# A change to a kernel

A Trainium2 kernel in raw Bass. Each change is traced through the code before it is run; then its result is given, and at the end why.

## The inputs

From the reference program:

~~~python
kernel_name = 'mk_dlrm_tower_d1_rec_r8_8b07ad'
~~~

The reference program's inputs, by name, type and shape:

~~~text
dense_ctx: float32 [2048, 16]
ids: int32 [2048, 39]
tbl_0: float32 [12500, 16]
tbl_1: float32 [1250, 16]
tbl_2: float32 [125000, 16]
tbl_3: float32 [1000, 16]
tbl_4: float32 [125000, 16]
tbl_5: float32 [12500, 16]
tbl_6: float32 [12500, 16]
tbl_7: float32 [1250, 16]
tbl_8: float32 [1250, 16]
tbl_9: float32 [1000, 16]
tbl_10: float32 [1000, 16]
tbl_11: float32 [1000, 16]
tbl_12: float32 [1000, 16]
tbl_13: float32 [1250, 16]
tbl_14: float32 [1250, 16]
tbl_15: float32 [1000, 16]
tbl_16: float32 [125000, 16]
tbl_17: float32 [12500, 16]
tbl_18: float32 [1250, 16]
tbl_19: float32 [1250, 16]
tbl_20: float32 [12500, 16]
tbl_21: float32 [125000, 16]
tbl_22: float32 [125000, 16]
tbl_23: float32 [1000, 16]
tbl_24: float32 [1250, 16]
tbl_25: float32 [1000, 16]
tbl_26: float32 [1000, 16]
tbl_27: float32 [1000, 16]
tbl_28: float32 [1000, 16]
tbl_29: float32 [12500, 16]
tbl_30: float32 [12500, 16]
tbl_31: float32 [1000, 16]
tbl_32: float32 [1000, 16]
tbl_33: float32 [12500, 16]
tbl_34: float32 [125000, 16]
tbl_35: float32 [125000, 16]
tbl_36: float32 [1250, 16]
tbl_37: float32 [1000, 16]
tbl_38: float32 [125000, 16]
W_top1: float32 [272, 512]
b_top1: float32 [512]
W_top2: float32 [512, 256]
b_top2: float32 [256]
W_top3: float32 [256, 1]
L0_rec_w0: float32 [39, 39, 128]
L0_rec_w1: float32 [39, 64, 128]
L0_rec_w2: float32 [39, 64, 128]
L0_rec_b0: float32 [128]
L0_rec_b1: float32 [128]
L0_rec_b2: float32 [128]
~~~

## The kernel

This version passes the check below. Parts that the changes do not touch are left out, as marked.

~~~python
import concourse.bass as bass
from concourse import mybir
from contextlib import ExitStack
F32 = mybir.dt.float32
I32 = mybir.dt.int32
F32R = mybir.dt.float32r
ALU = mybir.AluOpType
ACT = mybir.ActivationFunctionType
AXIS = mybir.AxisListType
B, F, D, P = 2048, 39, 16, 128
S = 128
HALF = S // 2
GROUPS = B // P
CHUNKS = 4
CB = P // CHUNKS
N = CB * D
DIAG = 3
T0 = 7
R0 = DIAG * F
R0_LAST = 2 * F
TX = 20
WRAP = 20
COLS = B * D
QUAD = 4
RING = 4
SL0, SLX = -(-T0 // QUAD), TX // QUAD
SLC = SL0 + 2 * SLX
L0_FIRST = range(0, T0, QUAD)
FIRST_TILE = (0, 4, 16, 8, 12)
V, G = "VectorE", "GpSimd"
SPLITS = {0: [(0, 0, 4, V)],
          1: [(0, 0, 2, V), (1, 0, 2, G), (1, 2, 2, V), (2, 0, 2, V), (2, 3, 1, G), (3, 0, 2, G),
              (4, 0, 2, G)],
          2: [(0, 0, 2, G), (1, 0, 2, G), (2, 0, 2, G), (2, 3, 1, V), (3, 0, 2, G), (3, 2, 2, V),
              (4, 0, 2, G)]}
EARLY = {1: 5, 2: 4}
SPLITS_C = sum(len(SPLITS[n]) for n in SPLITS)
def lows(n, engine):
    return sum(who == engine for _, _, _, who in SPLITS[n])
LOWS_C = {who: sum(lows(n, who) for n in SPLITS) for who in (V, G)}
assert lows(0, G) == 0
GATHERS_AHEAD = 31
GATHERS_AT = [(range(31, F), (1, 1, 1, 5, 0)), (range(0, 10), (1, 1, 1, 5, 2)),
              (range(10, 20), (1, 1, 1, 5, 2)), (range(20, 31), (1, 1, 1, 5, 3))]
NO_GATHERS = (range(0), (0, 0, 0, 0, 0))
assert all(len(fields) == sum(at) for fields, at in GATHERS_AT)
PARTS = 6
PLACES, tile = {}, 0
for n in (1, 0, 2):
    PLACES[n] = []
    for _, _, m, _ in SPLITS[n]:
        PLACES[n].append(tile % PARTS)
        tile += m if m > 1 else 0
assert all(place + m <= PARTS for n in SPLITS for (_, _, m, _), place in zip(SPLITS[n], PLACES[n]))
SPLIT_TILES = {n: [(FIRST_TILE if n else L0_FIRST)[k] + at + i
                   for k, at, m, _ in SPLITS[n] for i in range(m) if m > 1] for n in SPLITS}
PLAIN_TILES = {n: [t for t in range(TX - 1 if n else T0) if t not in SPLIT_TILES[n]] for n in SPLITS}
W_ORDER = (1, 2, 0)
W_SPLITS = {n: len(SPLIT_TILES[n]) + (n > 0) for n in SPLITS}
X0_DIAG_DMAS, X0_PAIRS_DMAS, ST_DMAS = 2 * DIAG, 3, 4
RAW_DMAS, WEIGHT_DMAS, TOP_DMAS = 2, 3, 10
H1, H2, DENSE = 512, 256, 16
DENSE_ROWS = 2 * 32 + DENSE
BT2, WT3 = 3 + H1 // P, 3 + (H1 + H2) // P
COLUMNS = WT3 + H2 // P
NB = 512
assert CB < NB < B and len(SPLITS[0]) == 1
def top_order():
    steps = []
    for n in range(B // NB + 1):
        if n < B // NB:
            steps += [("h1", n, m) for m in range(H1 // P)]
        if n > 0:
            steps += [("h2", n - 1, m) for m in range(H2 // P)] + [("y", n - 1, 0)]
    return steps
TOP_ORDER = top_order()
TOP_STEPS = len(TOP_ORDER)
def last_h1(n):
    return TOP_ORDER.index(("h1", n, H1 // P - 1)) + 1
def build(nc, tables, ids, dense_t, w0f, w0s, w1, w2, small, wt1, wt1c, wt2, out):
    xt = nc.dram_tensor("x0_transposed", [F + WRAP, COLS], F32, kind="Internal").ap()
    sums = nc.dram_tensor("sums", [2, P, B], F32, kind="Internal").ap()
    ctx = ExitStack()
    with ctx:
        def sb(name, shape, dt=F32):
            return ctx.enter_context(nc.sbuf_tensor(name, shape, dt))
        def ps(name):
            return ctx.enter_context(nc.psum_tensor(name, [P, N], F32))
        def sem(name):
            return ctx.enter_context(nc.semaphore(name))
        x0_pairs = [sb(f"x0_pairs{i}", [P, TX, N]) for i in range(2)]
        x0_diag = sb("x0_diag", [P, T0 + 1, N])
        prod = sb("prod", [P, RING, QUAD, N])
        hi_parts = sb("hi_parts", [P, PARTS, N], F32R)
        lo_parts = sb("lo_parts", [P, PARTS, N], F32R)
        half_parts = sb("half_parts", [P, N], F32R)
        logit01 = sb("logit01", [P, NB])
        logit2 = sb("logit2", [P, NB])
        idx = sb("idx", [P, F], I32)
# ... lines 100 to 108 left out
        def early_part(first, tiles):
            return x0_pairs[1][:, first:first + 4, :].rearrange("p a n -> p (a n)")[:, 0:tiles * S]
        w0_raw, w0_swapped = early_part(0, T0)[0:R0], early_part(4, T0)[0:R0]
        w_raw = [w0_raw[:, 0:W_SPLITS[0] * S], early_part(8, W_SPLITS[1]), early_part(12, W_SPLITS[2])]
        def top_part(first, n):
            return x0_pairs[0][:, first:first + n, :].rearrange("p a n -> p (a n)")
# ... lines 115 to 122 left out
        dense_parts = hi_parts[0:DENSE_ROWS, 0:B // N].rearrange("p t n -> p (t n)")
        wt1c_parts = half_parts[0:DENSE_ROWS]
        z = [ps("z0"), ps("z1"), ps("z2")]
        turned = [ps("turned0"), ps("turned1")]
        direct01 = ps("direct01")
        xk1, xk2 = ps("xk1"), ps("xk2")
        top = [z[0], z[1], direct01, xk1, xk2, z[2]]
        swapped_in = sem("swapped_in")
        raw_in = sem("raw_in")
        w0_summed = sem("w0_summed")
# ... lines 133 to 135 left out
        top_weights_in = sem("top_weights_in")
        ident_zero = sem("ident_zero")
        ident_ready = sem("ident_ready")
        idx_in = sem("idx_in")
        waits_held = sem("waits_held")
        gathered = sem("gathered")
        turned_ready = sem("turned_ready")
        stage_ready = sem("stage_ready")
        xt_stored = sem("xt_stored")
        x0_diag_in = sem("x0_diag_in")
        x0_pairs_in = [sem(f"x0_pairs_in{i}") for i in range(2)]
        prod_ready = sem("prod_ready")
        hi_ready = sem("hi_ready")
        lo_ready = {V: sem("lo_vector_ready"), G: sem("lo_gpsimd_ready")}
        slot_free = sem("slot_free")
        xk_ready = [sem("xk1_ready"), sem("xk2_ready")]
        direct01_ready = sem("direct01_ready")
# ... lines 153 to 160 left out
        top_hi_ready = sem("top_hi_ready")
        top_lo_ready = sem("top_lo_ready")
        y_stored = sem("y_stored")
        def low_part(engine, layer, pos, at, m, place, done):
            held, rows = prod[:, pos % RING], P if layer else R0
            if m == 1:
                engine.tensor_tensor(half_parts[0:HALF], held[0:HALF, at, :],
                                     half_parts[0:HALF].bitcast(F32),
                                     ALU.subtract).then_inc(done, 1)
            else:
                engine.tensor_tensor(lo_parts[0:rows, place:place + m, :], held[0:rows, at:at + m, :],
                                     hi_parts[0:rows, place:place + m, :].bitcast(F32),
                                     ALU.subtract).then_inc(done, 1)
        def diag_band(engine, chunk, i):
            rows = slice(i * F, (i + 1) * F)
            shifted = bass.AP(tensor=chunk.tensor, offset=chunk[i:i + F].offset,
                              ap=[[COLS, F], [DIAG * COLS, T0], [1, N]])
            engine.dma_start(x0_diag[rows, 0:T0, :], shifted).then_inc(x0_diag_in, 16)
            engine.dma_start(x0_diag[rows, T0, :], chunk[0:F]).then_inc(x0_diag_in, 16)
        def pairs_half(engine, chunk, c, half):
            src = chunk[half:half + F - 1].rearrange("(t two) n -> t two n", two=2)[:, 0, :]
            engine.dma_start(x0_pairs[c % 2][half * HALF:(half + 1) * HALF, 0:TX - 1, :],
                             src.partition_broadcast(HALF)).then_inc(x0_pairs_in[c % 2], 16)
        block = ctx.enter_context(nc.Block())
        @block.sync
        def _(sp):
            sp.dma_start(w0_swapped, w0s).then_inc(swapped_in, 16)
            sp.dma_start(w0_raw, w0f).then_inc(swapped_in, 16)
            plain = [len(PLAIN_TILES[n]) for n in (1, 2)]
            for raw, w, first in zip(w_raw[1:], (w1, w2), plain):
                sp.dma_start(raw.rearrange("p (t s) -> p t s", s=S), w[:, first:]).then_inc(raw_in, 16)
            loads = [(w_plain[1][:], w1[:, 0:plain[0]]), (w_plain[2][:], w2[:, 0:plain[1]]),
                     (columns[:], small)]
# ... lines 194 to 198 left out
            def ahead(value):
                return value if isinstance(value, int) else sp.snap(value)
            def store_group(bt):
                first = ahead(bt * (P * D))
                sp.wait_ge(stage_ready, 2 * (bt + 1))
                cols = xt[:, bass.ds(first, P * D)].rearrange(
                    "f (c e n) -> f c e n", c=CHUNKS, e=2)
                for half in range(2):
                    src = stage[half:2 * F:2].rearrange("p c d b -> p c (d b)")
                    sp.dma_start(cols[0:F, :, half, :], src).then_inc(xt_stored, 16)
                    sp.dma_start(cols[F:F + WRAP, :, half, :], src[0:WRAP]).then_inc(xt_stored, 16)
            def load_chunk(bt, c):
# ... lines 211 to 221 left out
                chunk = xt[:, bass.ds(first, N)]
                for i in range(DIAG - 1):
                    diag_band(sp, chunk, i)
                if not (isinstance(bt, int) and bt == c == 0):
                    sp.wait_ge(prod_ready, slots)
                pairs_half(sp, chunk, c, 0)
                src = chunk[F - 1:F].rearrange("o n -> (o n)")
                sp.dma_start(x0_pairs[c % 2][:, TX - 1, :], src.partition_broadcast(P)
                             ).then_inc(x0_pairs_in[c % 2], 16)
            def store_window(which, bt):
                window, stored = ((window01, window01_stored), (window2, window2_stored))[which]
                cols = sums[which, :, bass.ds(ahead(bt * P), P)]
                sp.dma_start(cols, window).then_inc(stored, 16)
            def load_top():
                sp.wait_ge(prod_ready, (GROUPS * CHUNKS - 1) * SLC + SL0 + 1)
                sp.wait_ge(window01_stored, 16 * GROUPS)
                sp.wait_ge(window2_stored, 16 * GROUPS)
# ... lines 239 to 253 left out
            def group(bt, last):
                for c in range(CHUNKS):
                    if c == 0:
                        sp.wait_ge(summed01, bt * CHUNKS + 1)
                        store_window(0, bt)
                    if c == 1:
                        sp.wait_ge(summed2, bt * CHUNKS + 2)
                        store_window(1, bt)
                    if c == 2 and not last:
                        store_group(bt + 1)
                    if c < CHUNKS - 1:
                        load_chunk(bt, c + 1)
                    elif not last:
                        load_chunk(bt + 1, 0)
                    else:
                        load_top()
# ... lines 270 to 277 left out
        def _(pool):
            nc.gpsimd.memset(ident[:], 0.0).then_inc(ident_zero, 1)
            pool.wait_ge(ident_zero, 1)
            nc.gpsimd.affine_select(out=ident[:], in_=ident[:], compare_op=ALU.not_equal, fill=1.0,
                                    base=0, pattern=[[-1, P]], channel_multiplier=1
                                    ).then_inc(ident_ready, 1)
            def load_indices(bt):
                pool.dma_start(idx[:], ids[bass.ds(bt * P, P), :]).then_inc(idx_in, 16)
            def start_group(bt, first):
                pool.wait_ge(idx_in, 16 * (bt + 1))
                if not first:
                    pool.wait_ge(turned_ready, 2 * bt)
                    pool.sem_inc(waits_held, 1)
            def gather(fields):
                for f in fields:
                    nc.gpsimd.indirect_dma_start(
                        out=emb[:, f * D:(f + 1) * D], out_offset=None, in_=tables[f],
                        in_offset=bass.IndirectOffsetOnAxis(ap=idx[:, f:f + 1], axis=0),
                    ).then_inc(gathered, 16)
            def lows_of(n, chunk, done, split, pos, gathers):
                for i, (k, at, m, who) in enumerate(SPLITS[n]):
                    if who == G:
                        pool.wait_ge(hi_ready, split + i + 1)
                        if done > 0:
                            pool.wait_ge(lo_ready[G], chunk * LOWS_C[G] + done)
                        low_part(nc.gpsimd, n, pos + k, at, m, PLACES[n][i], lo_ready[G])
                        done += 1
                        gather(next(gathers, []))
                return done
            def group(bt, fields_at):
                for c in range(CHUNKS):
                    chunk = bt * CHUNKS + c
                    fields, counts = fields_at[c]
                    ends = [sum(counts[:i + 1]) for i in range(len(counts))]
                    gathers = iter([fields[end - count:end] for end, count in zip(ends, counts)])
                    if c == 1 and len(fields):
                        pool.wait_ge(gathered, 16 * (bt + 2) * F)
                        pool.sem_inc(waits_held, 1)
                        load_indices(bt + 2)
                        start_group(bt + 2, False)
                    split, pos = len(SPLITS[0]) + chunk * SPLITS_C, SL0 + c * SLC
                    done = lows_of(1, chunk, 0, split, pos, gathers)
                    split, pos = split + len(SPLITS[1]), pos + SLX
                    if not (isinstance(bt, int) and bt == GROUPS - 1 and c == CHUNKS - 1):
                        split, pos = split + len(SPLITS[0]), pos + SL0
                    lows_of(2, chunk, done, split, pos, iter([]))
                    gather(next(gathers))
            load_indices(0)
            start_group(0, True)
            gather(range(F))
            pool.wait_ge(gathered, 16 * F)
            load_indices(1)
            start_group(1, False)
            gather(range(0, GATHERS_AHEAD))
            with pool.Fori(0, GROUPS - 2) as bt:
                group(bt, GATHERS_AT)
            group(GROUPS - 2, GATHERS_AT[:1] + [NO_GATHERS] * (CHUNKS - 1))
            group(GROUPS - 1, [NO_GATHERS] * CHUNKS)
        @block.vector
        def _(dve):
            dve.sem_inc(slot_free, RING)
            nc.vector.memset(window01, 0.0).then_inc(summed01, 1)
            nc.vector.memset(window2, 0.0).then_inc(windows_zero, 1)
            dve.wait_ge(swapped_in, 32)
            split = W_SPLITS[0] * S
            nc.vector.tensor_tensor(w_raw[0], w_raw[0], w0_swapped[:, 0:split], ALU.add
                                    ).then_inc(w0_summed, 1)
            nc.vector.tensor_tensor(w_plain[0][0:R0].rearrange("p t s -> p (t s)"), w0_raw[:, split:],
                                    w0_swapped[:, split:], ALU.add).then_inc(w0_summed, 1)
            for i, n in enumerate(W_ORDER):
                rows = w_raw[n].shape[0]
                dve.wait_ge(w_hi_ready, i + 1)
                nc.vector.tensor_tensor(w_lo[n][0:rows].rearrange("p t s -> p (t s)"), w_raw[n],
                                        w_hi[n][0:rows].bitcast(F32).rearrange("p t s -> p (t s)"),
                                        ALU.subtract).then_inc(w_split, 1)
            def product(slot, pos, a, xk):
                rows, n = a.shape[0], a.shape[1]
                dve.wait_ge(slot_free, slot + 1)
                nc.vector.tensor_tensor(prod[0:rows, pos % RING, 0:n, :], a,
                                        xk.unsqueeze(1).broadcast_to([rows, n, N]),
                                        ALU.mult).then_inc(prod_ready, 1)
            def subtract(late, split):
                for n, pos, place, k, at, m, who in late:
                    if who == V:
                        dve.wait_ge(hi_ready, split + 1)
                        low_part(nc.vector, n, pos + k, at, m, place, lo_ready[V])
                    split += 1
                return split
            def splits_of(n, pos, slot):
                return [(n, pos, place, *s) for s, place in zip(SPLITS[n], PLACES[n]) if s[0] == slot]
            def products(n, copies, xk, slot, pos, late, split):
                first_tile, rows, tiles = (FIRST_TILE, P, TX) if n else (L0_FIRST, R0, T0)
                for k, first in enumerate(first_tile):
                    product(slot + k, pos + k, copies[0:rows, first:min(first + QUAD, tiles), :],
                            xk[0:rows])
                    split = subtract(late, split)
                    late = splits_of(n, pos, k)
                return late, split
            def sum01(bt, c):
                dve.wait_ge(direct01_ready, 2 * (bt * CHUNKS + c) + 2)
                if c == 0:
                    dve.wait_ge(window01_stored, 16 * (bt + 1))
                nc.vector.tensor_reduce(window01[:, c * CB:(c + 1) * CB],
                                        direct01[:].rearrange("p (d b) -> p b d", b=CB),
                                        AXIS.X, ALU.add).then_inc(summed01, 1)
            def sum2(bt, c):
                dve.wait_ge(direct2_ready, bt * CHUNKS + c + 1)
                if c == 1:
                    dve.wait_ge(window2_stored, 16 * (bt + 1))
                at = (c + CHUNKS - 1) % CHUNKS * CB
                nc.vector.tensor_reduce(window2[:, at:at + CB],
                                        z[2][:].rearrange("p (d b) -> p b d", b=CB),
                                        AXIS.X, ALU.add).then_inc(summed2, 1)
            dve.wait_ge(x0_diag_in, 16 * X0_DIAG_DMAS)
            late, split = products(0, x0_diag, x0_diag[:, T0, :], 0, 0, [], 0)
            subtract(late, split)
            nc.vector.memset(z[2][:], 0.0).then_inc(summed2, 1)
            def group(bt, last):
                for c in range(CHUNKS):
                    chunk = bt * CHUNKS + c
                    slot, pos = SL0 + chunk * SLC, SL0 + c * SLC
                    split = len(SPLITS[0]) + chunk * SPLITS_C
                    copies = x0_pairs[c % 2]
                    dve.wait_ge(x0_pairs_in[c % 2],
                                16 * X0_PAIRS_DMAS * (bt * (CHUNKS // 2) + c // 2 + 1))
                    dve.wait_ge(xk_ready[0], chunk + 1)
                    late, split = products(1, copies, xk1, slot, pos, [], split)
                    slot, pos = slot + SLX, pos + SLX
                    if not (last and c == CHUNKS - 1):
                        dve.wait_ge(x0_diag_in, 16 * X0_DIAG_DMAS * (chunk + 2))
                        late, split = products(0, x0_diag, x0_diag[:, T0, :], slot, pos,
                                                     late, split)
                        slot, pos = slot + SL0, pos + SL0
                    split = subtract(late, split)
                    sum2(bt, c)
                    dve.wait_ge(xk_ready[1], chunk + 1)
                    late = []
                    for k in range(SLX):
                        product(slot + k, pos + k, copies[:, FIRST_TILE[k]:FIRST_TILE[k] + QUAD, :],
                                xk2[:])
                        if k == 1:
                            sum01(bt, c)
                        split = subtract(late, split)
                        late = splits_of(2, pos, k)
                    split = subtract(late, split)
            with dve.Fori(0, GROUPS - 1) as bt:
                group(bt, False)
            group(GROUPS - 1, True)
            dve.wait_ge(top_hi_ready, 1)
            rows = slice(DENSE_ROWS - DENSE, DENSE_ROWS)
            nc.vector.tensor_tensor(wt1c_parts[rows], wt1c_sb[rows], wt1c_parts[rows].bitcast(F32),
                                    ALU.subtract).then_inc(top_lo_ready, 1)
            for n in range(B // NB):
                if n == 1:
                    sum2(GROUPS, 0)
                dve.wait_ge(top_hi_ready, n + 2)
                rows, cols = slice(32, 64), slice(n * NB, (n + 1) * NB)
                nc.vector.tensor_tensor(dense_parts[rows, cols], dense_sb[rows, cols],
                                        dense_parts[rows, cols].bitcast(F32),
                                        ALU.subtract).then_inc(top_lo_ready, 1)
        @block.scalar
        def _(act):
            def fill_stage(bt):
                if not (isinstance(bt, int) and bt == 0):
                    act.wait_ge(xt_stored, 16 * ST_DMAS * bt)
                for q in range(2):
                    act.wait_ge(turned_ready, 2 * bt + q + 1)
                    nc.scalar.copy(stage[0:2 * F, :, 4 * q:4 * q + 4, :].rearrange("p c d b -> p d c b"),
                                   turned[q][0:2 * F].rearrange("p (d c b) -> p d c b", d=4, c=CHUNKS)
                                   ).then_inc(stage_ready, 1)
            def round_splits(n, some, slot, pos, used_by):
                rows = P if n else R0
                for (k, at, m, _), place in list(zip(SPLITS[n], PLACES[n]))[some]:
                    act.wait_ge(prod_ready, slot + k + 1)
                    held = prod[0:rows, (pos + k) % RING]
                    if m == 1:
                        nc.scalar.copy(half_parts[:], held[:, at, :]).then_inc(hi_ready, 1)
                    else:
                        act.wait_ge(slot_free, RING + used_by[place + m - 1] + 1)
                        nc.scalar.copy(hi_parts[0:rows, place:place + m, :], held[:, at:at + m, :]
                                       ).then_inc(hi_ready, 1)
                        used_by.update({place + i: slot + k for i in range(m)})
            def hand_on(layer, xk, b, slots):
                act.wait_ge(slot_free, RING + slots)
                nc.scalar.activation(xk[0:HALF], z[layer][0:HALF], ACT.Relu, bias=b[0:HALF])
                nc.scalar.activation(xk[HALF:P], z[layer][0:HALF], ACT.Relu, bias=b[0:HALF]
                                     ).then_inc(xk_ready[layer], 1)
            def chunk_columns(bt, c):
                first = bt * (P * D) + c * N
                return xt[:, bass.ds(first if isinstance(bt, int) else act.snap(first), N)]
            def load_last_band(bt, c):
                if c == 0:
                    act.wait_ge(xt_stored, 16 * ST_DMAS * (bt + 1))
                act.wait_ge(summed2, bt * CHUNKS + c)
                diag_band(nc.scalar, chunk_columns(bt, c), DIAG - 1)
            def load_second_half(bt, c):
                if c == 0:
                    act.wait_ge(xt_stored, 16 * ST_DMAS * (bt + 1))
                pairs_half(nc.scalar, chunk_columns(bt, c), c, 1)
            def direct_0():
                nc.scalar.activation(direct01[HALF:P], z[0][HALF:P], ACT.Relu, bias=b0_sb[HALF:P]
                                     ).then_inc(direct01_ready, 1)
            def direct_2(chunk, slots):
                act.wait_ge(slot_free, RING + slots)
                act.wait_ge(summed2, chunk + 1)
                nc.scalar.activation(z[2][:], z[2][:], ACT.Relu, bias=b2_sb
                                     ).then_inc(direct2_ready, 1)
            act.wait_ge(raw_in, 16 * RAW_DMAS)
            for n in W_ORDER:
                if n == 0:
                    act.wait_ge(w0_summed, 1)
                nc.scalar.copy(w_hi[n][0:w_raw[n].shape[0]].rearrange("p t s -> p (t s)"), w_raw[n]
                               ).then_inc(w_hi_ready, 1)
            act.wait_ge(weights_in, 16 * WEIGHT_DMAS)
            fill_stage(0)
            act.wait_ge(xt_stored, 16 * ST_DMAS)
            act.wait_ge(w0_summed, 2)
            act.wait_ge(w_split, 3)
            diag_band(nc.scalar, chunk_columns(0, 0), DIAG - 1)
            pairs_half(nc.scalar, chunk_columns(0, 0), 0, 1)
            assert len(SPLITS[0]) == 1
            (k, at, m, _), = SPLITS[0]
            act.wait_ge(prod_ready, k + 1)
            nc.scalar.copy(hi_parts[0:R0, 0:m, :], prod[0:R0, k, at:at + m, :]).then_inc(hi_ready, 1)
            hand_on(0, xk1, b0_sb, SL0)
            direct_0()
            load_last_band(0, 1)
            def group(bt, last):
                before = SL0 + bt * CHUNKS * SLC
                used_by = {place + i: before - SLX + k for (k, _, m, _), place
                           in zip(SPLITS[2], PLACES[2]) if m > 1 for i in range(m)}
                for c in range(CHUNKS):
                    chunk = bt * CHUNKS + c
                    slot, pos = SL0 + chunk * SLC, SL0 + c * SLC
                    act.wait_ge(prod_ready, slot + 1)
                    if c < CHUNKS - 1:
                        load_second_half(bt, c + 1)
                    elif not last:
                        load_second_half(bt + 1, 0)
                    round_splits(1, slice(0, EARLY[1]), slot, pos, used_by)
                    direct_2(chunk, slot)
                    round_splits(1, slice(EARLY[1], None), slot, pos, used_by)
                    slot, pos = slot + SLX, pos + SLX
                    if not (last and c == CHUNKS - 1):
                        round_splits(0, slice(0, None), slot, pos, used_by)
                    hand_on(1, xk2, b1_sb, slot)
                    nc.scalar.activation(direct01[0:HALF], z[1][HALF:P], ACT.Relu, bias=b1_sb[HALF:P]
                                         ).then_inc(direct01_ready, 1)
                    if c + 2 < CHUNKS:
                        load_last_band(bt, c + 2)
                    elif not last:
                        load_last_band(bt + 1, c + 2 - CHUNKS)
                    if c == 1 and not last:
                        fill_stage(bt + 1)
                    if last and c == CHUNKS - 1:
                        round_splits(2, slice(0, None), slot, pos, used_by)
                    else:
                        slot, pos = slot + SL0, pos + SL0
                        round_splits(2, slice(0, EARLY[2]), slot, pos, used_by)
                        hand_on(0, xk1, b0_sb, slot)
                        act.wait_ge(summed01, chunk + 2)
                        direct_0()
                        round_splits(2, slice(EARLY[2], None), slot, pos, used_by)
            with act.Fori(0, GROUPS - 1) as bt:
                group(bt, False)
            group(GROUPS - 1, True)
            act.wait_ge(top_weights_in, 16 * TOP_DMAS)
            act.wait_ge(slot_free, RING + SLC * CHUNKS * GROUPS)
            nc.scalar.copy(wt1c_parts, wt1c_sb).then_inc(top_hi_ready, 1)
            for n in range(B // NB):
                cols = slice(n * NB, (n + 1) * NB)
                nc.scalar.copy(dense_parts[:, cols], dense_sb[:, cols]).then_inc(top_hi_ready, 1)
                if n == 0:
                    direct_2(GROUPS * CHUNKS, SLC * CHUNKS * GROUPS)
# ... lines 552 to 563 left out
        def _(pe):
            def transpose_group(bt):
                pe.wait_ge(gathered, 16 * F * (bt + 1))
                if not (isinstance(bt, int) and bt == 0):
                    pe.wait_ge(stage_ready, 2 * bt)
                for d in range(D // 2):
                    ins = nc.tensor.transpose(turned[d // 4][0:2 * F, d % 4 * P:(d % 4 + 1) * P],
                                              emb[:, d:F * D:D // 2], ident[:])
                    if d % 4 == 3:
                        ins.then_inc(turned_ready, 1)
            def plain_part(n, t, i, held, first, last):
                rows = P if n else R0_LAST if t + i == T0 - 1 else R0
                w = w_plain[n][0:rows, PLAIN_TILES[n].index(t + i), :]
                return nc.tensor.matmul(z[n][:], w, held[0:rows, i, :], start=first, stop=last)
# ... lines 578 to 596 left out
            def layer(n, slot, pos, lows):
                first_tile = FIRST_TILE if n else L0_FIRST
                last_slot = len(first_tile) - 1
                for k, t in enumerate(first_tile):
                    held = prod[:, (pos + k) % RING]
                    here = [s for s in zip(SPLITS[n], PLACES[n]) if s[0][0] == k]
                    places = range(QUAD if n else min(QUAD, T0 - t))
                    plain = [i for i in places
                             if not any(at <= i < at + m for (_, at, m, _), _ in here)]
                    pe.wait_ge(prod_ready, slot + k + 1)
                    for i in plain:
                        ins = plain_part(n, t, i, held, k == 0 and i == plain[0],
                                         k == last_slot and not here and i == plain[-1])
                    for i, (s, place) in enumerate(here):
                        ins = split_part(n, t, s, place, lows, False,
                                         k == last_slot and i == len(here) - 1)
                        lows[s[3]] = lows[s[3]] + 1
                    ins.then_inc(slot_free, 1)
            def layer0(slot, pos, lows):
                pe.wait_ge(prod_ready, slot + SL0)
                held = prod[:, (pos + SL0 - 1) % RING]
                t = L0_FIRST[SL0 - 1]
                for i in range(T0 - t):
                    plain_part(0, t, i, held, i == 0, False)
                s, = SPLITS[0]
                split_part(0, 0, s, PLACES[0][0], lows, False, True).then_inc(slot_free, SL0)
                lows[s[3]] = lows[s[3]] + 1
# ... lines 624 to 629 left out
            def group(bt, last):
                for c in range(CHUNKS):
                    chunk = bt * CHUNKS + c
                    slot, pos = SL0 + chunk * SLC, SL0 + c * SLC
                    lows = {V: len(SPLITS[0]) + chunk * LOWS_C[V], G: chunk * LOWS_C[G]}
                    if c == 1 and not last:
                        transpose_group(bt + 1)
                    pe.wait_ge(direct01_ready, 2 * chunk + 1)
                    layer(1, slot, pos, lows)
                    slot, pos = slot + SLX, pos + SLX
                    if not (last and c == CHUNKS - 1):
                        layer0(slot, pos, lows)
                        slot, pos = slot + SL0, pos + SL0
                    pe.wait_ge(summed2, chunk + 2)
                    layer(2, slot, pos, lows)
            with pe.Fori(0, GROUPS - 1) as bt:
                group(bt, False)
            group(GROUPS - 1, True)
            pe.wait_ge(top_weights_in, 16 * TOP_DMAS)
            pe.wait_ge(summed01, GROUPS * CHUNKS + 1)
            pe.wait_ge(summed2, GROUPS * CHUNKS + 1)
            pe.wait_ge(direct01_ready, 2 * GROUPS * CHUNKS)
            for step, (kind, n, m) in enumerate(TOP_ORDER):
                acc = top[step % len(top)]
# ... lines 654 to 675 left out
def kernel(**inputs):
# ... lines 677 to 685 left out
        t, rows = j // DIAG, slice(j % DIAG * F, (j % DIAG + 1) * F)
# ... lines 687 to 689 left out
    def by_tile(w, n):
        rows = w.reshape(F * HALF, S)
        tiles = [rows[t * P:(t + 1) * P] for t in PLAIN_TILES[n] + SPLIT_TILES[n]]
        tiles.append(np.concatenate([rows[(TX - 1) * P:]] * 2))
        return np.ascontiguousarray(np.stack(tiles, axis=1))
    def thrice(rows):
        out = np.zeros((DENSE_ROWS, rows.shape[1]), rows.dtype)
        for first in (0, 32, 64):
            out[first:first + DENSE] = rows
        return out
# ... lines 700 to 714 left out
    aps = {k: nc.dram_tensor(k, a.shape, mybir.dt.from_np(a.dtype), kind="ExternalInput").ap()
           for k, a in arrays.items()}
    out = nc.dram_tensor("out_y", (1, B), F32, kind="ExternalOutput").ap()
# ... lines 718 to 722 left out
~~~

## The check

Each version is built for the chip and then run in the instruction-level simulator with its race detector on. The run must end, and the outputs must be finite and agree with the reference within bounds. A version can fail by a data race, a semaphore race, a deadlock, NaN or inf, wrong values, a read of memory that it has not written, or a refusal by the build. The simulator fills memory that was never written with NaN and refuses most reads of bytes that still belong to an earlier tile. The race detector takes semaphore waits and drains, with what follows from them, as order. Queue order serves between TensorE's matmuls and transposes, except in the row-tile case below; on another engine it does not order a compute instruction's write after an earlier compute instruction's read, whatever the distance. It also counts as data races, when nothing orders them, two engines on one PSUM bank and 32-partition quadrant, reads included; two matmuls from different row tiles of one tiling mode into one bank and quadrant; and two Pool instructions in which different Q7 cores both read or both write the same 16 partitions, the cores being counted from each operand's start partition. A wait on an engine's compute instruction covers its earlier compute instructions. Most reads of SBUF or PSUM bytes last written under another tensor's name are refused, padding included.

## Change 1, to the kernel above

~~~diff
--- before.py
+++ after.py
@@ -29,26 +29,25 @@
 FIRST_TILE = (0, 4, 16, 8, 12)
 V, G = "VectorE", "GpSimd"
 SPLITS = {0: [(0, 0, 4, V)],
-          1: [(0, 0, 2, V), (1, 0, 2, G), (1, 2, 2, V), (2, 0, 2, V), (2, 3, 1, G), (3, 0, 2, G),
-              (4, 0, 2, G)],
-          2: [(0, 0, 2, G), (1, 0, 2, G), (2, 0, 2, G), (2, 3, 1, V), (3, 0, 2, G), (3, 2, 2, V),
+          1: [(0, 0, 2, G), (1, 0, 2, G), (2, 0, 2, V), (2, 3, 1, V), (3, 0, 2, V), (4, 0, 2, V)],
+          2: [(0, 0, 2, G), (1, 0, 2, G), (2, 0, 2, G), (2, 3, 1, G), (3, 0, 2, G), (3, 2, 2, G),
               (4, 0, 2, G)]}
 EARLY = {1: 5, 2: 4}
 SPLITS_C = sum(len(SPLITS[n]) for n in SPLITS)
 def lows(n, engine):
     return sum(who == engine for _, _, _, who in SPLITS[n])
 LOWS_C = {who: sum(lows(n, who) for n in SPLITS) for who in (V, G)}
-assert lows(0, G) == 0
-GATHERS_AHEAD = 31
-GATHERS_AT = [(range(31, F), (1, 1, 1, 5, 0)), (range(0, 10), (1, 1, 1, 5, 2)),
-              (range(10, 20), (1, 1, 1, 5, 2)), (range(20, 31), (1, 1, 1, 5, 3))]
-NO_GATHERS = (range(0), (0, 0, 0, 0, 0))
-assert all(len(fields) == sum(at) for fields, at in GATHERS_AT)
+COPIES_C = lows(1, V)
+assert lows(0, G) == lows(2, V) == 0
+GATHERS_AHEAD = 20
+GATHERS_AT = [range(20, 30), range(30, F), range(0, 10), range(10, 20)]
 PARTS = 6
 PLACES, tile = {}, 0
 for n in (1, 0, 2):
     PLACES[n] = []
     for _, _, m, _ in SPLITS[n]:
+        if tile % PARTS + m > PARTS:
+            tile = 0
         PLACES[n].append(tile % PARTS)
         tile += m if m > 1 else 0
 assert all(place + m <= PARTS for n in SPLITS for (_, _, m, _), place in zip(SPLITS[n], PLACES[n]))
@@ -123,9 +122,11 @@
         dense_parts = hi_parts[0:DENSE_ROWS, 0:B // N].rearrange("p t n -> p (t n)")
         wt1c_parts = half_parts[0:DENSE_ROWS]
         z = [ps("z0"), ps("z1"), ps("z2")]
-        turned = [ps("turned0"), ps("turned1")]
+        hi_copy = ctx.enter_context(nc.psum_tensor("hi_copy", [P, 2, N], F32))
+        turned = [hi_copy[:, 0, :], hi_copy[:, 1, :]]
         direct01 = ps("direct01")
         xk1, xk2 = ps("xk1"), ps("xk2")
+        xk0 = xk2
         top = [z[0], z[1], direct01, xk1, xk2, z[2]]
         swapped_in = sem("swapped_in")
         raw_in = sem("raw_in")
@@ -136,6 +137,7 @@
         top_weights_in = sem("top_weights_in")
         ident_zero = sem("ident_zero")
         ident_ready = sem("ident_ready")
+        first_idx_in = sem("first_idx_in")
         idx_in = sem("idx_in")
         waits_held = sem("waits_held")
         gathered = sem("gathered")
@@ -146,6 +148,8 @@
         x0_pairs_in = [sem(f"x0_pairs_in{i}") for i in range(2)]
         prod_ready = sem("prod_ready")
         hi_ready = sem("hi_ready")
+        hi_copied = sem("hi_copied")
+        xk0_ready = sem("xk0_ready")
         lo_ready = {V: sem("lo_vector_ready"), G: sem("lo_gpsimd_ready")}
         slot_free = sem("slot_free")
         xk_ready = [sem("xk1_ready"), sem("xk2_ready")]
@@ -161,16 +165,17 @@
         top_hi_ready = sem("top_hi_ready")
         top_lo_ready = sem("top_lo_ready")
         y_stored = sem("y_stored")
-        def low_part(engine, layer, pos, at, m, place, done):
+        def low_part(engine, layer, pos, at, m, place, copy, done):
             held, rows = prod[:, pos % RING], P if layer else R0
             if m == 1:
-                engine.tensor_tensor(half_parts[0:HALF], held[0:HALF, at, :],
-                                     half_parts[0:HALF].bitcast(F32),
+                hi = direct01[0:HALF] if copy else half_parts[0:HALF].bitcast(F32)
+                engine.tensor_tensor(half_parts[0:HALF], held[0:HALF, at, :], hi,
                                      ALU.subtract).then_inc(done, 1)
             else:
+                hi = (hi_copy[0:rows, 0:m, :] if copy else
+                      hi_parts[0:rows, place:place + m, :].bitcast(F32))
                 engine.tensor_tensor(lo_parts[0:rows, place:place + m, :], held[0:rows, at:at + m, :],
-                                     hi_parts[0:rows, place:place + m, :].bitcast(F32),
-                                     ALU.subtract).then_inc(done, 1)
+                                     hi, ALU.subtract).then_inc(done, 1)
         def diag_band(engine, chunk, i):
             rows = slice(i * F, (i + 1) * F)
             shifted = bass.AP(tensor=chunk.tensor, offset=chunk[i:i + F].offset,
@@ -184,6 +189,7 @@
         block = ctx.enter_context(nc.Block())
         @block.sync
         def _(sp):
+            sp.dma_start(idx[:], ids[0:P, :]).then_inc(first_idx_in, 16)
             sp.dma_start(w0_swapped, w0s).then_inc(swapped_in, 16)
             sp.dma_start(w0_raw, w0f).then_inc(swapped_in, 16)
             plain = [len(PLAIN_TILES[n]) for n in (1, 2)]
@@ -222,7 +228,9 @@
                 chunk = xt[:, bass.ds(first, N)]
                 for i in range(DIAG - 1):
                     diag_band(sp, chunk, i)
-                if not (isinstance(bt, int) and bt == c == 0):
+                if isinstance(bt, int) and bt == c == 0:
+                    sp.wait_ge(x0_diag_in, 16 * X0_DIAG_DMAS)
+                else:
                     sp.wait_ge(prod_ready, slots)
                 pairs_half(sp, chunk, c, 0)
                 src = chunk[F - 1:F].rearrange("o n -> (o n)")
@@ -284,8 +292,10 @@
             def load_indices(bt):
                 pool.dma_start(idx[:], ids[bass.ds(bt * P, P), :]).then_inc(idx_in, 16)
             def start_group(bt, first):
-                pool.wait_ge(idx_in, 16 * (bt + 1))
-                if not first:
+                if first:
+                    pool.wait_ge(first_idx_in, 16)
+                else:
+                    pool.wait_ge(idx_in, 16 * bt)
                     pool.wait_ge(turned_ready, 2 * bt)
                     pool.sem_inc(waits_held, 1)
             def gather(fields):
@@ -294,35 +304,31 @@
                         out=emb[:, f * D:(f + 1) * D], out_offset=None, in_=tables[f],
                         in_offset=bass.IndirectOffsetOnAxis(ap=idx[:, f:f + 1], axis=0),
                     ).then_inc(gathered, 16)
-            def lows_of(n, chunk, done, split, pos, gathers):
+            def lows_of(n, chunk, done, split, pos):
                 for i, (k, at, m, who) in enumerate(SPLITS[n]):
                     if who == G:
                         pool.wait_ge(hi_ready, split + i + 1)
                         if done > 0:
                             pool.wait_ge(lo_ready[G], chunk * LOWS_C[G] + done)
-                        low_part(nc.gpsimd, n, pos + k, at, m, PLACES[n][i], lo_ready[G])
+                        low_part(nc.gpsimd, n, pos + k, at, m, PLACES[n][i], False, lo_ready[G])
                         done += 1
-                        gather(next(gathers, []))
                 return done
             def group(bt, fields_at):
                 for c in range(CHUNKS):
                     chunk = bt * CHUNKS + c
-                    fields, counts = fields_at[c]
-                    ends = [sum(counts[:i + 1]) for i in range(len(counts))]
-                    gathers = iter([fields[end - count:end] for end, count in zip(ends, counts)])
-                    if c == 1 and len(fields):
+                    split, pos = len(SPLITS[0]) + chunk * SPLITS_C, SL0 + c * SLC
+                    done = lows_of(1, chunk, 0, split, pos)
+                    if c == 2 and len(fields_at[c]):
+                        start_group(bt + 2, False)
+                    gather(fields_at[c])
+                    split, pos = split + len(SPLITS[1]), pos + SLX
+                    if not (isinstance(bt, int) and bt == GROUPS - 1 and c == CHUNKS - 1):
+                        split, pos = split + len(SPLITS[0]), pos + SL0
+                    lows_of(2, chunk, done, split, pos)
+                    if c == 1 and len(fields_at[2]):
                         pool.wait_ge(gathered, 16 * (bt + 2) * F)
                         pool.sem_inc(waits_held, 1)
                         load_indices(bt + 2)
-                        start_group(bt + 2, False)
-                    split, pos = len(SPLITS[0]) + chunk * SPLITS_C, SL0 + c * SLC
-                    done = lows_of(1, chunk, 0, split, pos, gathers)
-                    split, pos = split + len(SPLITS[1]), pos + SLX
-                    if not (isinstance(bt, int) and bt == GROUPS - 1 and c == CHUNKS - 1):
-                        split, pos = split + len(SPLITS[0]), pos + SL0
-                    lows_of(2, chunk, done, split, pos, iter([]))
-                    gather(next(gathers))
-            load_indices(0)
             start_group(0, True)
             gather(range(F))
             pool.wait_ge(gathered, 16 * F)
@@ -331,8 +337,8 @@
             gather(range(0, GATHERS_AHEAD))
             with pool.Fori(0, GROUPS - 2) as bt:
                 group(bt, GATHERS_AT)
-            group(GROUPS - 2, GATHERS_AT[:1] + [NO_GATHERS] * (CHUNKS - 1))
-            group(GROUPS - 1, [NO_GATHERS] * CHUNKS)
+            group(GROUPS - 2, GATHERS_AT[:2] + [range(0)] * 2)
+            group(GROUPS - 1, [range(0)] * CHUNKS)
         @block.vector
         def _(dve):
             dve.sem_inc(slot_free, RING)
@@ -357,21 +363,30 @@
                                         xk.unsqueeze(1).broadcast_to([rows, n, N]),
                                         ALU.mult).then_inc(prod_ready, 1)
             def subtract(late, split):
-                for n, pos, place, k, at, m, who in late:
+                for n, pos, copy, place, k, at, m, who in late:
                     if who == V:
-                        dve.wait_ge(hi_ready, split + 1)
-                        low_part(nc.vector, n, pos + k, at, m, place, lo_ready[V])
+                        if copy is None:
+                            dve.wait_ge(hi_ready, split + 1)
+                        else:
+                            dve.wait_ge(hi_copied, copy + 1)
+                        low_part(nc.vector, n, pos + k, at, m, place, copy is not None, lo_ready[V])
                     split += 1
                 return split
-            def splits_of(n, pos, slot):
-                return [(n, pos, place, *s) for s, place in zip(SPLITS[n], PLACES[n]) if s[0] == slot]
-            def products(n, copies, xk, slot, pos, late, split):
+            def splits_of(n, pos, slot, chunk):
+                copies, here = 0, []
+                for s, place in zip(SPLITS[n], PLACES[n]):
+                    copy = chunk * COPIES_C + copies if n == 1 else None
+                    copies += s[3] == V
+                    if s[0] == slot:
+                        here.append((n, pos, copy, place, *s))
+                return here
+            def products(n, copies, xk, slot, pos, late, split, chunk):
                 first_tile, rows, tiles = (FIRST_TILE, P, TX) if n else (L0_FIRST, R0, T0)
                 for k, first in enumerate(first_tile):
                     product(slot + k, pos + k, copies[0:rows, first:min(first + QUAD, tiles), :],
                             xk[0:rows])
                     split = subtract(late, split)
-                    late = splits_of(n, pos, k)
+                    late = splits_of(n, pos, k, chunk)
                 return late, split
             def sum01(bt, c):
                 dve.wait_ge(direct01_ready, 2 * (bt * CHUNKS + c) + 2)
@@ -388,8 +403,8 @@
                 nc.vector.tensor_reduce(window2[:, at:at + CB],
                                         z[2][:].rearrange("p (d b) -> p b d", b=CB),
                                         AXIS.X, ALU.add).then_inc(summed2, 1)
-            dve.wait_ge(x0_diag_in, 16 * X0_DIAG_DMAS)
-            late, split = products(0, x0_diag, x0_diag[:, T0, :], 0, 0, [], 0)
+            dve.wait_ge(xk0_ready, 1)
+            late, split = products(0, x0_diag, xk0, 0, 0, [], 0, 0)
             subtract(late, split)
             nc.vector.memset(z[2][:], 0.0).then_inc(summed2, 1)
             def group(bt, last):
@@ -401,25 +416,20 @@
                     dve.wait_ge(x0_pairs_in[c % 2],
                                 16 * X0_PAIRS_DMAS * (bt * (CHUNKS // 2) + c // 2 + 1))
                     dve.wait_ge(xk_ready[0], chunk + 1)
-                    late, split = products(1, copies, xk1, slot, pos, [], split)
+                    late, split = products(1, copies, xk1, slot, pos, [], split, chunk)
                     slot, pos = slot + SLX, pos + SLX
                     if not (last and c == CHUNKS - 1):
-                        dve.wait_ge(x0_diag_in, 16 * X0_DIAG_DMAS * (chunk + 2))
-                        late, split = products(0, x0_diag, x0_diag[:, T0, :], slot, pos,
-                                                     late, split)
+                        dve.wait_ge(xk0_ready, chunk + 2)
+                        late, split = products(0, x0_diag, xk0, slot, pos, late, split, chunk)
                         slot, pos = slot + SL0, pos + SL0
                     split = subtract(late, split)
                     sum2(bt, c)
                     dve.wait_ge(xk_ready[1], chunk + 1)
-                    late = []
                     for k in range(SLX):
                         product(slot + k, pos + k, copies[:, FIRST_TILE[k]:FIRST_TILE[k] + QUAD, :],
                                 xk2[:])
                         if k == 1:
                             sum01(bt, c)
-                        split = subtract(late, split)
-                        late = splits_of(2, pos, k)
-                    split = subtract(late, split)
             with dve.Fori(0, GROUPS - 1) as bt:
                 group(bt, False)
             group(GROUPS - 1, True)
@@ -443,11 +453,11 @@
                 for q in range(2):
                     act.wait_ge(turned_ready, 2 * bt + q + 1)
                     nc.scalar.copy(stage[0:2 * F, :, 4 * q:4 * q + 4, :].rearrange("p c d b -> p d c b"),
-                                   turned[q][0:2 * F].rearrange("p (d c b) -> p d c b", d=4, c=CHUNKS)
+                                   turned[q][0:2 * F, :].rearrange("p (d c b) -> p d c b", d=4, c=CHUNKS)
                                    ).then_inc(stage_ready, 1)
-            def round_splits(n, some, slot, pos, used_by):
+            def round_splits(n, some, slot, pos, used_by, chunk):
                 rows = P if n else R0
-                for (k, at, m, _), place in list(zip(SPLITS[n], PLACES[n]))[some]:
+                for i, ((k, at, m, who), place) in list(enumerate(zip(SPLITS[n], PLACES[n])))[some]:
                     act.wait_ge(prod_ready, slot + k + 1)
                     held = prod[0:rows, (pos + k) % RING]
                     if m == 1:
@@ -457,6 +467,18 @@
                         nc.scalar.copy(hi_parts[0:rows, place:place + m, :], held[:, at:at + m, :]
                                        ).then_inc(hi_ready, 1)
                         used_by.update({place + i: slot + k for i in range(m)})
+                    if n == 1 and who == V:
+                        copies = [s for s in SPLITS[1][0:i] if s[3] == V]
+                        if m == 1:
+                            nc.scalar.copy(direct01[0:HALF].bitcast(F32R), held[0:HALF, at, :]
+                                           ).then_inc(hi_copied, 1)
+                        else:
+                            if any(s[2] == m for s in copies):
+                                last = max(j for j, s in enumerate(copies) if s[2] == m)
+                                act.wait_ge(lo_ready[V],
+                                            len(SPLITS[0]) + chunk * LOWS_C[V] + last + 1)
+                            nc.scalar.copy(hi_copy[:, 0:m, :].bitcast(F32R), held[:, at:at + m, :]
+                                           ).then_inc(hi_copied, 1)
             def hand_on(layer, xk, b, slots):
                 act.wait_ge(slot_free, RING + slots)
                 nc.scalar.activation(xk[0:HALF], z[layer][0:HALF], ACT.Relu, bias=b[0:HALF])
@@ -474,6 +496,9 @@
                 if c == 0:
                     act.wait_ge(xt_stored, 16 * ST_DMAS * (bt + 1))
                 pairs_half(nc.scalar, chunk_columns(bt, c), c, 1)
+            def copy_xk0(chunk):
+                act.wait_ge(x0_diag_in, 16 * X0_DIAG_DMAS * (chunk + 1))
+                nc.scalar.copy(xk0[0:R0], x0_diag[0:R0, T0, :]).then_inc(xk0_ready, 1)
             def direct_0():
                 nc.scalar.activation(direct01[HALF:P], z[0][HALF:P], ACT.Relu, bias=b0_sb[HALF:P]
                                      ).then_inc(direct01_ready, 1)
@@ -494,6 +519,7 @@
             act.wait_ge(w0_summed, 2)
             act.wait_ge(w_split, 3)
             diag_band(nc.scalar, chunk_columns(0, 0), DIAG - 1)
+            copy_xk0(0)
             pairs_half(nc.scalar, chunk_columns(0, 0), 0, 1)
             assert len(SPLITS[0]) == 1
             (k, at, m, _), = SPLITS[0]
@@ -514,12 +540,15 @@
                         load_second_half(bt, c + 1)
                     elif not last:
                         load_second_half(bt + 1, 0)
-                    round_splits(1, slice(0, EARLY[1]), slot, pos, used_by)
+                    round_splits(1, slice(0, EARLY[1]), slot, pos, used_by, chunk)
                     direct_2(chunk, slot)
-                    round_splits(1, slice(EARLY[1], None), slot, pos, used_by)
+                    if not (last and c == CHUNKS - 1):
+                        copy_xk0(chunk + 1)
+                    round_splits(1, slice(EARLY[1], None), slot, pos, used_by, chunk)
                     slot, pos = slot + SLX, pos + SLX
                     if not (last and c == CHUNKS - 1):
-                        round_splits(0, slice(0, None), slot, pos, used_by)
+                        round_splits(0, slice(0, None), slot, pos, used_by, chunk)
+                        act.wait_ge(prod_ready, slot + SL0)
                     hand_on(1, xk2, b1_sb, slot)
                     nc.scalar.activation(direct01[0:HALF], z[1][HALF:P], ACT.Relu, bias=b1_sb[HALF:P]
                                          ).then_inc(direct01_ready, 1)
@@ -527,17 +556,17 @@
                         load_last_band(bt, c + 2)
                     elif not last:
                         load_last_band(bt + 1, c + 2 - CHUNKS)
-                    if c == 1 and not last:
-                        fill_stage(bt + 1)
                     if last and c == CHUNKS - 1:
-                        round_splits(2, slice(0, None), slot, pos, used_by)
+                        round_splits(2, slice(0, None), slot, pos, used_by, chunk)
                     else:
                         slot, pos = slot + SL0, pos + SL0
-                        round_splits(2, slice(0, EARLY[2]), slot, pos, used_by)
+                        round_splits(2, slice(0, EARLY[2]), slot, pos, used_by, chunk)
                         hand_on(0, xk1, b0_sb, slot)
                         act.wait_ge(summed01, chunk + 2)
                         direct_0()
-                        round_splits(2, slice(EARLY[2], None), slot, pos, used_by)
+                        round_splits(2, slice(EARLY[2], None), slot, pos, used_by, chunk)
+                    if c == 1 and not last:
+                        fill_stage(bt + 1)
             with act.Fori(0, GROUPS - 1) as bt:
                 group(bt, False)
             group(GROUPS - 1, True)
@@ -632,14 +661,14 @@
                     chunk = bt * CHUNKS + c
                     slot, pos = SL0 + chunk * SLC, SL0 + c * SLC
                     lows = {V: len(SPLITS[0]) + chunk * LOWS_C[V], G: chunk * LOWS_C[G]}
-                    if c == 1 and not last:
-                        transpose_group(bt + 1)
                     pe.wait_ge(direct01_ready, 2 * chunk + 1)
                     layer(1, slot, pos, lows)
                     slot, pos = slot + SLX, pos + SLX
                     if not (last and c == CHUNKS - 1):
                         layer0(slot, pos, lows)
                         slot, pos = slot + SL0, pos + SL0
+                    if c == 1 and not last:
+                        transpose_group(bt + 1)
                     pe.wait_ge(summed2, chunk + 2)
                     layer(2, slot, pos, lows)
             with pe.Fori(0, GROUPS - 1) as bt:
~~~

### Trace

1. The hunks, in order.
 - SPLITS: layer 1 becomes G, G, V, V, V, V. Layer 2 becomes all G. COPIES_C = 4, and the gather schedule and PLACES change.
 - PSUM: `hi_copy [P,2,N]` replaces turned0/turned1, which become views of it. `xk0 = xk2`.
 - Semaphores: first_idx_in, hi_copied and xk0_ready are new.
 - low_part: hi may come from hi_copy or from direct01[0:HALF].
 - SP: loads the first indices and waits for x0_diag_in before the first pairs.
 - Pool: gathers regrouped, load_indices at the end of c == 1, start_group at c == 2.
 - VectorE: waits hi_copied for layer 1, multiplies layer 0 by xk0, and loses its layer 2 lows.
 - ScalarE: round_splits also writes copies into PSUM. copy_xk0 is new, hand_on(1) gains a prod_ready wait, and fill_stage moves to the end of c == 1.
 - PE: transpose_group moves after layer0.

2. PSUM space. N = 32*16 = 512 fp32, one bank. z takes 3 banks, hi_copy 2, direct01 1, xk1 and xk2 2: eight in total, as before.

3. Operand legality. VectorE takes `held` from SBUF and hi from PSUM, and the product takes x0_diag from SBUF and xk0 from PSUM. The Trainium skill's PSUM page allows a VectorE instruction one PSUM tensor input, and each has one. ScalarE's writes into hi_copy and direct01 are 4-byte. Pool's lows read only hi_parts, half_parts and prod, all SBUF.

4. PLACES with the new reset. Layer 1 gives 0, 2, 4, (0), 0, 2, and tile reaches 10. Layer 0 has 10 % 6 + 4 = 8 > 6, so tile resets and its place is 0. Layer 2 gives 4, 0, 2, (4), 4, 0, 2. Does each reuse wait for the right slot? Layer 0 waits used_by[3] = layer 1 slot 4, which covers slot 3 too. Next chunk's index 0 waits layer 2 slot 3, index 1 layer 2 slot 4, index 2 layer 2 slot 3. For bt = 0, used_by[1] = 2-5+3 = 0 and used_by[3] = 1, the two slots of the first layer 0. These agree.

5. lo_ready[V] counts. LOWS_C[V] = 4 + 1 = 5. VectorE's order in a chunk is layer 1 indices 2, 3, 4, 5, then layer 0. ScalarE's wait before copy 2 is 1 + 5*chunk + 1, which is copy 0's subtraction; before copy 3 it is 1 + 5*chunk + 3, copy 2's. So no copy overwrites one that VectorE still reads within a chunk. hi_copied waits are 4*chunk + 1 to 4*chunk + 4, matching four increments.

6. Could that chain deadlock? VectorE subtracts indices 2 and 3 after product 3, index 4 after product 4, index 5 after layer 0's first product, which needs xk0_ready >= chunk+2. copy_xk0(chunk+1) comes before index 5's copy on ScalarE, after direct_2, whose slots are the previous chunk's. Index 4's copy waits only for index 2's subtraction and slot 0. The x0_diag bands were issued a chunk earlier on ScalarE; SP's come from load_chunk, partly left out. No cycle appears in the printed lines.

7. xk0 and xk2 in one bank. copy_xk0 follows `act.wait_ge(slot_free, RING + slots)` in direct_2, so all products of the previous layer 2 are complete. hand_on(1, xk2) follows `act.wait_ge(prod_ready, slot + SL0)`, so both layer 0 products have read xk0. Closed by those two waits.

8. direct01[0:HALF] as a copy. The earlier reader is sum01 of the previous chunk, and `act.wait_ge(summed01, chunk + 2)` came before. The later writer, the z[1] activation, follows hand_on(1)'s slot_free wait. PE frees slot 2 only with index 3's low; split_part is left out, but `lows` exists to count that. direct_0 writes partitions 64-127, other quadrants.

9. Gathers. 20 ahead, then 10 + 9 in c = 0, 1 complete a group, and 10 + 10 start the next. idx_in: load_indices(1) gives 16, and start_group(bt+2) waits 16*(bt+2), that is 32 at bt = 0 after load 2. turned_ready waits 2*(bt+2) = 4, two transposed groups. The final groups drop loads 16 and up. Pool issues c = 1's gathers before layer 2's lows, so PE's transposes can start. idx's first load has its own semaphore, and the reload follows the gathered wait.

10. hi_copy and turned now share bytes. Transposes at c = 1: PE has passed layer 1's lows, so VectorE has read copy 3. PE against the older fill_stage: `pe.wait_ge(stage_ready, 2 * bt)` covers it. Initial fill_stage(0) is followed on ScalarE by `act.wait_ge(xt_stored, 16 * ST_DMAS)`, which implies stage_ready through SP, so chunk 0's copy is safe.

11. Remaining pair: fill_stage(bt+1) at the end of c = 1 reads `turned[q][0:2 * F, :]` on ScalarE, and chunk c = 2 writes `hi_copy[:, 0:m, :].bitcast(F32R)` on ScalarE at index 2. Both touch partitions 0-77 of both banks. Is there a wait between them that reaches back to the read? Take bt = 0, chunk 2: slot = 2 + 2*12 = 26. ScalarE passes:
 - prod_ready >= 27.
 - A pairs DMA issue.
 - Index 0: slot_free >= 4 + 24 + 1 = 29.
 - Index 1: prod_ready >= 28 and slot_free >= 30.
 - Index 2: prod_ready >= 29 and slot_free >= 29.
 - Then the write. Copy 0 has no lo_ready wait, since `copies` is empty.

12. What do those values imply? slot_free 30 means slots 0 to 25 are freed, the end of chunk 1's layer 2. PE needed hi_ready from chunk 1's round_splits(2), which ScalarE issued before fill_stage. prod_ready 29 is product slot 28, which waits slot_free >= 29, x0_pairs_in of chunk 2 and xk_ready[0] of chunk 2, all from before fill_stage. VectorE has not yet waited on any chunk 2 hi; indices 0 and 1 belong to Pool.

13. Could stage_ready return by another path? SP waits on it in store_group at c = 2, giving xt_stored, and then loads chunk 3's bands. ScalarE sees those only in copy_xk0(chunk+1), after direct_2 and so after the index 2 and 4 copies. load_last_band(bt+1, 0), with its xt_stored wait, is later still. PE's stage_ready wait is a whole group later. Nothing printed orders fill_stage's reads before that write. The check states that queue order on ScalarE does not order a write after an earlier read.

14. Weighing. Slot, place, gather and xk0 bookkeeping closes. The unordered read of `turned` followed by ScalarE's write to the same bytes occurs on every non-last group at c = 2, whatever the schedule. The expected failure is a data race at the first chunk 2; values would probably be right, since the queue is in order.

Verdict before the run: it fails with a data race (chance of passing: 15 in 100).

### Result

The version failed with a data race.

~~~text
RaceCondition: Single-core race (core 0)
WRITE(hi_copy) without proper synchronization with prior op READ(hi_copy) which is Activation instruction #74, but this WRITE is only synchronized with Activation instructions through #73.
Prior Instruction I-2010 : ACT TensorCopy wait:S[turned_ready]>=R[Activation_tmp_2007] out=[dt.float32@stage_set:[[1024, 78], [32, 4], [256, 4], [1, 32]]] in=[dt.float32@hi_copy_set:[[1024, 78], [1, 512]]]  update:S[stage_ready]++1
Current Instruction I-2042 : ACT TensorCopy out=[dt.float32r@hi_copy_set:[[1024, 128], [1, 1024]]] in=[dt.float32@prod_set:[[8192, 128], [1, 1024]]]  update:S[hi_copied]++1
~~~

## Trying a fix

Steps 11 to 13 found this fault: ACT instruction #74 is a `fill_stage` read of `hi_copy` on 78 partitions, I-2042 is the first 128-partition copy of chunk 2, and its waits reach only #73. ScalarE must wait for `stage_ready` to count both reads before that copy.

~~~diff
--- before.py
+++ after.py
@@ -541,4 +541,6 @@
                     elif not last:
                         load_second_half(bt + 1, 0)
+                    if c == 2 and not last:
+                        act.wait_ge(stage_ready, 2 * (bt + 2))
                     round_splits(1, slice(0, EARLY[1]), slot, pos, used_by, chunk)
                     direct_2(chunk, slot)
~~~

`fill_stage(0)` brings `stage_ready` to 2 and `fill_stage(bt + 1)` to 2 * (bt + 2), so the wait covers both reads before any chunk 2 copy. It counts only increments of earlier ScalarE instructions, so it adds no cycle. Group 15 fills no stage and needs no wait. The remaining risk is a fault past chunk 2 that the stop hid, for instance in the left-out lines. The printed bookkeeping closes, so a pass is more likely. Chance of passing: 77 in 100.

The patched version passed the check.

The pass confirms that the wait closes the race and that nothing else in the simulated run fails the check; the patched version was not run on a chip. The patch cures the fault. Placed before indices 0 and 1, it also orders their copies after the reads, which the fault does not call for; just before index 2's copy into `hi_copy` would do. "the first 128-partition copy of chunk 2" is false: it is the first into `hi_copy`, while the `hi_parts` copies of indices 0 to 2 come before it and also write 128 partitions.

## Why change 1 failed

The deciding rule is the check's: queue order on ScalarE does not order a write after an earlier read. Formerly `turned` had its own two tensors, written only by TensorE, which waited on `stage_ready`.

On a chip harm is unlikely (not run). The Trainium skill's PSUM page calls ScalarE's queue strict FIFO and its ScalarE page gives about 93 ns of overlap between neighbours, while several copies lie between; that the write therefore comes after the read is inferred.

The trace in hindsight. The forecast of a data race was right, and steps 11 to 13 decided it.

One step is false: step 6, "Index 4's copy waits only for index 2's subtraction and slot 0". It also passes `act.wait_ge(prod_ready, slot + k + 1)`, that is slot + 4; no cycle follows from it.

Steps 8, 10 and 12 lean on the unprinted `split_part`, and steps 6 and 13 on the partly printed `load_chunk`. The patched version's pass settles in the simulator the doubts about deadlock, xk0 sharing, direct01 and gathers. No second fault showed.

To carry over. When a change makes two formerly separate buffers share bytes, pair the reads of one use with the later writes of the other, those on the same engine included. Follow the write's waits back to see whether any rests on the completion of the read, of a later compute instruction on the read's engine, or of a drain there.
